# A change to a kernel

A Trainium2 kernel in raw Bass. Each change is traced through the code before it is run; then its result is given, and at the end why.

## The inputs

From the reference program:

~~~python
kernel_name = 'mk_xattn_seq_d4_seqx_r8_2e4dce'
~~~

The reference program's inputs, by name, type and shape:

~~~text
x: float32 [4, 256, 256]
ctx_2048: float32 [4, 256, 256]
mask_BxS2_bf1: bool [4, 256]
L0_xattn_ln1_w: float32 [256]
L0_xattn_ln1_b: float32 [256]
L0_xattn_ln2_w: float32 [256]
L0_xattn_ln2_b: float32 [256]
L0_xattn_maa_x: float32 [256]
L0_xattn_maa_w1: float32 [256, 160]
L0_xattn_maa_w2: float32 [5, 32, 256]
L0_xattn_maa_stack: float32 [5, 256]
L0_xattn_time_decay: float32 [256]
L0_xattn_decay_w1: float32 [256, 64]
L0_xattn_decay_w2: float32 [64, 256]
L0_xattn_faaaa: float32 [32, 8]
L0_xattn_Wr: float32 [256, 256]
L0_xattn_Wk: float32 [256, 256]
L0_xattn_Wv: float32 [256, 256]
L0_xattn_Wg: float32 [256, 256]
L0_xattn_Wo: float32 [256, 256]
L0_xattn_gn_w: float32 [256]
L0_xattn_gn_b: float32 [256]
L0_xattn_ffn_maa_k: float32 [256]
L0_xattn_ffn_maa_r: float32 [256]
L0_xattn_ffn_Wk: float32 [256, 256]
L0_xattn_ffn_Wr: float32 [256, 256]
L0_xattn_ffn_Wv: float32 [256, 256]
L1_xattn_Wq: float32 [256, 256]
L1_xattn_Wk: float32 [256, 256]
L1_xattn_Wv: float32 [256, 256]
L1_xattn_Wo: float32 [256, 256]
L1_xattn_ln_gamma: float32 [256]
L1_xattn_ln_beta: float32 [256]
L1_xattn_gate: float32 [1]
L2_xattn_ln1_w: float32 [256]
L2_xattn_ln1_b: float32 [256]
L2_xattn_ln2_w: float32 [256]
L2_xattn_ln2_b: float32 [256]
L2_xattn_maa_x: float32 [256]
L2_xattn_maa_w1: float32 [256, 160]
L2_xattn_maa_w2: float32 [5, 32, 256]
L2_xattn_maa_stack: float32 [5, 256]
L2_xattn_time_decay: float32 [256]
L2_xattn_decay_w1: float32 [256, 64]
L2_xattn_decay_w2: float32 [64, 256]
L2_xattn_faaaa: float32 [32, 8]
L2_xattn_Wr: float32 [256, 256]
L2_xattn_Wk: float32 [256, 256]
L2_xattn_Wv: float32 [256, 256]
L2_xattn_Wg: float32 [256, 256]
L2_xattn_Wo: float32 [256, 256]
L2_xattn_gn_w: float32 [256]
L2_xattn_gn_b: float32 [256]
L2_xattn_ffn_maa_k: float32 [256]
L2_xattn_ffn_maa_r: float32 [256]
L2_xattn_ffn_Wk: float32 [256, 256]
L2_xattn_ffn_Wr: float32 [256, 256]
L2_xattn_ffn_Wv: float32 [256, 256]
L3_xattn_ln1_scale: float32 [256]
L3_xattn_ln1_offset: float32 [256]
L3_xattn_wq1: float32 [256, 2048]
L3_xattn_bq1: float32 [2048]
L3_xattn_wk1: float32 [256, 2048]
L3_xattn_bk1: float32 [2048]
L3_xattn_wv1: float32 [256, 2048]
L3_xattn_bv1: float32 [2048]
L3_xattn_wo1: float32 [2048, 256]
L3_xattn_bo1: float32 [256]
L3_xattn_bias_k1: float32 [1, 1, 16, 128]
L3_xattn_bias_v1: float32 [1, 1, 16, 128]
L3_xattn_ln2_scale: float32 [256]
L3_xattn_ln2_offset: float32 [256]
L3_xattn_wq2: float32 [256, 2048]
L3_xattn_bq2: float32 [2048]
L3_xattn_wk2: float32 [256, 2048]
L3_xattn_bk2: float32 [2048]
L3_xattn_wv2: float32 [256, 2048]
L3_xattn_bv2: float32 [2048]
L3_xattn_wo2: float32 [2048, 256]
L3_xattn_bo2: float32 [256]
L3_xattn_bias_k2: float32 [1, 1, 16, 128]
L3_xattn_bias_v2: float32 [1, 1, 16, 128]
L3_xattn_ln_mlp_scale: float32 [256]
L3_xattn_ln_mlp_offset: float32 [256]
L3_xattn_w_fc1: float32 [256, 1024]
L3_xattn_b_fc1: float32 [1024]
L3_xattn_w_fc2: float32 [1024, 256]
L3_xattn_b_fc2: float32 [256]
~~~

## The kernel

This version passes the check below. Parts that the changes do not touch are left out, as marked.

~~~python
from contextlib import ExitStack
import concourse.bass as bass
from concourse import mybir
F32 = mybir.dt.float32
F32R = mybir.dt.float32r
U8 = mybir.dt.uint8
ALU = mybir.AluOpType
ACT = mybir.ActivationFunctionType
AX_X = mybir.AxisListType.X
P = 128
B, T, E = 4, 256, 256
NTOK = B * T
C = E // P
TILES = NTOK // P
HALF = 512
S = 8
EPS = 1e-5
# ... lines 18 to 23 left out
W1, W2, DW1, DW2 = 0, 2 * 256, 2 * 256 + 5 * 256, 2 * 256 + 5 * 256 + 2 * 128
WK, WV, WR, WG, WO, FK, FR, FV = (DW2 + 256 + 512 * i for i in range(8))
NW = FV + 512
LN1W, LN1B, LN2W, LN2B, MAAX, STACK, TD, GNW, GNB, FMK, FMR = 0, 2, 4, 6, 8, 10, 20, 22, 24, 26, 28
UCOL = 30
# ... lines 29 to 35 left out
QUARTERS = (0, 2, 1, 3)
def build_program(nc, x_in, ctx_in, mask_in, prev_in, s0_in, const_in, wrk_in, vec_in, veca_in,
                  w1l_in, w3_in, wv_in, rows_in, bv_in, biasv_in, fc1_in, fc2_in, out):
    with ExitStack() as stack:
        def sem(name):
            return stack.enter_context(nc.semaphore(name))
        def sb(name, shape, dt=F32, where=stack):
            return where.enter_context(nc.sbuf_tensor(name, shape, dt))
        X = sb("X", [P, TILES, E])
        XNT = sb("XNT", [P, TILES, E])
        STAT = sb("STAT", [P, TILES, 6])
        MV = sb("MV", [P, TILES, 2])
        VL = sb("VL", [P, TILES])
        VE = sb("VE", [P, TILES])
        CONST = sb("CONST", [P, 3, P])
        IDENT, CENTER, MEAN8 = CONST[:, 0, :], CONST[:, 1, :], CONST[:, 2, :]
        EPSC = sb("EPSC", [P, 1])
        VEC = sb("VEC", [P, 2, NV])
        VECA = sb("VECA", [P, NVA])
        PREV = sb("PREV", [P, 2, TILES])
        S0 = sb("S0", [P, S * S])
        CTh = sb("CTh", [P, C, NTOK], F32R)
        CTl = sb("CTl", [P, C, NTOK], F32R)
        KV1 = sb("KV1", [P, 2, 2048])
        K1 = KV1[:, 0, :].rearrange("p (c t) -> p c t", c=C)
        V1 = KV1[:, 1, :].rearrange("p (m d) -> p m d", m=TILES)
        W1L = sb("W1L", [P, 4, C, E])
        BFC2 = sb("BFC2", [P, E])
        CF = sb("CF", [P, T])
        with ExitStack() as scope:
            AR = sb("AR", [P, 14 * 2048 + 16 + 2056], F32, scope)
            WRK = sb("WRK", [P, NW], F32, scope)
        with ExitStack() as scope:
            Q1h = sb("Q1h", [P, C, NTOK], F32R, scope)
            Q1l = sb("Q1l", [P, C, NTOK], F32R, scope)
# ... lines 71 to 76 left out
            VM = sb("VM", [P, 2, TILES, P], F32, scope)
            ZV = sb("ZV", [P, TILES, D1], F32, scope)
# ... lines 79 to 85 left out
        XT1 = P1R[:, :].rearrange("p (c t) -> p c t", c=C)
        AOT = XT1
        with ExitStack() as scope:
            WQK = sb("WQK", [P, 2, E], F32, scope)
            WV3 = sb("WV3", [P, C, 2 * D3], F32, scope)
            WQKh = sb("WQKh", [P, 2, 2, E], F32R, scope)
            HF = sb("HF", [P, C, NTOK], F32, scope)
            Hh = sb("Hh", [P, C, NTOK], F32R, scope)
# ... lines 94 to 97 left out
            V3h = sb("V3h", [P, TILES, 2 * D3], F32R, scope)
            WQKl = sb("WQKl", [P, 2, 2, E], F32R, scope)
            WVh = sb("WVh", [P, C, 2 * D3], F32R, scope)
            WVl = sb("WVl", [P, C, 2 * D3], F32R, scope)
            Hl = sb("Hl", [P, C, NTOK], F32R, scope)
            WO3 = sb("WO3", [P, E], F32, scope)
            BV = sb("BV", [P, 2 * D3], F32, scope)
            HB = sb("HB", [P, 2, 3], F32, scope)
# ... lines 106 to 108 left out
            V3l = sb("V3l", [P, TILES, 2 * D3], F32R, scope)
# ... lines 110 to 118 left out
            PB = sb("PB", [P, TILES, 32], F32, scope)
# ... lines 120 to 124 left out
        with ExitStack() as scope:
            HM3 = sb("HM3", [P, C, NTOK], F32, scope)
            G3 = sb("G3", [P, FT, NTOK], F32, scope)
        FC1 = W1L[:, :, :, :].rearrange("p w c e -> p (w c e)").rearrange("p (c f) -> p c f", c=C)
# ... lines 129 to 136 left out
        X5 = [fm(2), fm(3), fm(4)]
        KT, VT, RT, WT = (fm(i) for i in (5, 6, 7, 8))
        KS, VS, RS, WS = (fm(i) for i in (9, 10, 11, 12))
        M1 = slot(11).rearrange("p (m t) -> p m t", m=2)
# ... lines 141 to 147 left out
              for i in (0, 1)]
        AS, ATT, SQ, SD, YT = (fm(i) for i in (4, 9, 10, 11, 12))
        XK, XR, KK, KK2, RR, FT1 = (fm(i) for i in (2, 3, 4, 5, 6, 7))
        CRAW = slot(9).rearrange("p (m d) -> p m d", m=TILES)
# ... lines 152 to 160 stand in the diff
        ct_hi, ct_lo, at_ready, k1_proj, k1_out, v1_proj, v1_ready, mask_f, mask_b = (
            sem(n) for n in ("ct_hi", "ct_lo", "at_ready", "k1_proj", "k1_out", "v1_proj",
                             "v1_ready", "mask_f", "mask_b"))
        xn_ready, sx_ready, xmix_ready, m1_ready, m1_tanh, mix_ready, mix_scaled, x5_ready = (
            sem(n) for n in ("xn_ready", "sx_ready", "xmix_ready", "m1_ready", "m1_tanh", "mix_ready",
                             "mix_scaled", "x5_ready"))
        proj_ready, proj_out, decay_e, gate_th, g_ready = (
            sem(n) for n in ("proj_ready", "proj_out", "decay_e", "gate_th", "g_ready"))
        moved = {n: sem(f"moved_{n}") for n in ("w", "k", "v", "r", "a0", "a1")}
# ... lines 170 to 177 stand in the diff
                             "fv_mul"))
        xt_ready, q1_proj, q1_hi, q1_lo, km_hi, km_lo, vm_clear, vm_ready = (
            sem(n) for n in ("xt_ready", "q1_proj", "q1_hi", "q1_lo", "km_hi", "km_lo", "vm_clear", "vm_ready"))
        sc_ready, sc_masked, sc_max, p1_ready, p1_inv, p1_scaled, p1_turned, pt_out, pv_done = (
            sem(n) for n in ("sc_ready", "sc_masked", "sc_max", "p1_ready", "p1_inv", "p1_scaled", "p1_turned",
                             "pt_out", "pv_done"))
        ao_turned, out1_ready = sem("ao_turned"), sem("out1_ready")
        ld_wqk, ld_wo3, ld_wv, ld_bv = (sem(n) for n in ("ld_wqk", "ld_wo3", "ld_wv", "ld_bv"))
        ld_wo, ld_aux, ld_bo, ld_fc1, ld_fc2, ld_bfc2 = (
            sem(n) for n in ("ld_wo", "ld_aux", "ld_bo", "ld_fc1", "ld_fc2", "ld_bfc2"))
        hb_ready = sem("hb_ready")
        h_rows, h_hi, h_lo, wqk_hi, wqk_lo, wo_hi, wo_lo, wv_hi, wv_lo, key_hi, key_lo = (
            sem(n) for n in ("h_rows", "h_hi", "h_lo", "wqk_hi", "wqk_lo", "wo_hi", "wo_lo", "wv_hi", "wv_lo",
                             "key_hi", "key_lo"))
        qk_full, qk_hi, qk_lo, v_full, v_added, v_hi, v_lo, o_full, o_added = (
            sem(n) for n in ("qk_full", "qk_hi", "qk_lo", "v_full", "v_added", "v_hi", "v_lo", "o_full",
                             "o_added"))
        s3_ready, s3_max, s3_shift, p3_ready, p3_inv, p3_scaled, p3_bias, p3_turned, pt3_hi, pt3_lo = (
            sem(n) for n in ("s3_ready", "s3_max", "s3_shift", "p3_ready", "p3_inv", "p3_scaled", "p3_bias",
                             "p3_turned", "pt3_hi", "pt3_lo"))
        c3_ready, c3_hi, c3_lo = sem("c3_ready"), sem("c3_hi"), sem("c3_lo")
        pb_clear, pb_one, aux_ready, waux_out, pb_turned, pbt_out = (
            sem(n) for n in ("pb_clear", "pb_one", "aux_ready", "waux_out", "pb_turned", "pbt_out"))
        hm_ready, fc1_ready, gelu_out, fc2_ready = (
            sem(n) for n in ("hm_ready", "fc1_ready", "gelu_out", "fc2_ready"))
        stored = sem("stored")
# ... lines 204 to 206 left out
        def ln_moments(dve, n, src, pairs):
            tiles = [2 * pair + k for pair in pairs for k in range(2)]
            for m in tiles:
                nc.vector.bn_stats(STAT[:, m, :], src[:, m, :]).then_inc(ln_stats, 1)
            for m in tiles:
                dve.wait_ge(ln_stats, TILES * n + m + 1)
                nc.vector.bn_aggr(MV[:, m, :], STAT[:, m, :]).then_inc(ln_mv, 1)
        def ln_normalise(dve, n, src, pairs, dst=None):
            dst = XNT if dst is None else dst
            for pair in pairs:
                t = slice(2 * pair, 2 * pair + 2)
                dve.wait_ge(ln_root, 4 * n + pair + 1)
                nc.vector.reciprocal(VE[:, t], VL[:, t]).then_inc(ln_inv, 1)
            for pair in pairs:
                dve.wait_ge(ln_inv, 4 * n + pair + 1)
                for m in (2 * pair, 2 * pair + 1):
                    nc.vector.tensor_scalar(dst[:, m, :], src[:, m, :], MV[:, m, 0:1], VE[:, m:m + 1],
                                            ALU.subtract, ALU.mult).then_inc(ln_rows, 1)
        def ln_dve(dve, n, src, pairs):
            ln_moments(dve, n, src, pairs)
            ln_normalise(dve, n, src, pairs)
        def ln_pair(dve, n, pair, x_count):
            dve.wait_ge(x_sum, x_count)
            ln_moments(dve, n, X, [pair])
            if pair % 2:
                ln_normalise(dve, n, X, [pair - 1, pair])
        def ln_act(act, n, pairs=(0, 1, 2, 3)):
            for pair in pairs:
                t = slice(2 * pair, 2 * pair + 2)
                act.wait_ge(ln_mv, TILES * n + 2 * pair + 2)
                nc.scalar.activation(VL[:, t], MV[:, t, 1], ACT.Sqrt, bias=EPSC[:, 0:1]).then_inc(ln_root, 1)
        def turn(pe, src, c, hf, where):
            for k in range(4):
                last = nc.tensor.transpose(banks[where[2 * c + hf]][:, k * P:(k + 1) * P],
                                           src[:, 4 * hf + k, c * P:(c + 1) * P], IDENT)
            last.then_inc(turned, 1)
        def ln_turn(pe, n, where, halves=(0, 1)):
            for hf in halves:
                pe.wait_ge(ln_rows, TILES * n + 4 * hf + 4)
                for c in range(C):
                    turn(pe, XNT, c, hf, where)
        LOW, HIGH, SPARE = (0, 1, 2, 3), (4, 5, 6, 7), (0, 1, 2, 4)
        TURN_ORDER = [(c, hf) for hf in range(2) for c in range(C)]
# ... lines 250 to 265 left out
        def products(case, s):
# ... lines 267 to 272 left out
            else:
# ... lines 274 to 277 left out
                return [(*x, PRODUCT_BANKS[(at + k + m) % 4], (before + line)[k + m]) for m, x in enumerate(todo)]
            return [(*x, PRODUCT_BANKS[(at + m) % 4], (before + line)[m]) for m, x in enumerate(todo)]
# ... lines 280 to 292 left out
            with eng.Fori(8 * a + 1, 8 * a + 7) as i:
                pair(i, "steady")
            pair(8 * a + 7, "last")
        def lagged(case, s, lag):
# ... lines 297 to 308 stand in the diff
                    sp.wait_ge(ready, n0 + 2 * hf + 2)
                    for b in (2 * hf, 2 * hf + 1):
                        for c in range(C):
                            p0 = 32 * b + 16 * c
# ... lines 313 to 318 stand in the diff
                    sp.wait_ge(aux_ready, 1)
                    load_aux(1)
                    load_output_bias(0)
                sp.wait_ge(att_out, 4 * (li + 1))
                for b in range(B):
                    for c in range(C):
# ... lines 325 to 328 left out
            sp.dma_start(MU8[:, :], mask_in.to_broadcast([P, B * T])).then_inc(ld_mask, 16)
            sp.dma_start(WRK[:, :], wrk_in[1]).then_inc(ld_wrk, 16)
# ... lines 331 to 390 left out
            for pair in range(4):
                sp.wait_ge(x_sum, 22 + pair)
                sp.dma_start(out.rearrange("b (h p) d -> p (b h) d", p=P)[:, 2 * pair:2 * pair + 2, :],
                             X[:, 2 * pair:2 * pair + 2, :]).then_inc(stored, 16)
            sp.wait_ge(stored, 64)
        @block.tensor
        def _(pe):
            def proj(bank, w, col, rhs, hf, m=0, stride=E):
                for c in range(C):
                    last = nc.tensor.matmul(banks[bank][:, :], w[:, col + stride * c + P * m:col + stride * c + P * m + P],
                                            rhs[:, 4 * c + 2 * hf:4 * c + 2 * hf + 2, :], start=(c == 0),
                                            stop=(c == C - 1))
                return last
            def rows(bank, w, rhs, pair):
                for k in range(2):
                    m = 2 * pair + k
                    for c in range(C):
                        last = nc.tensor.matmul(banks[bank][:, k * E:(k + 1) * E],
                                                rhs[:, 4 * c + m // 2, (m % 2) * P:(m % 2) * P + P],
# ... lines 410 to 416 stand in the diff
            def context_rows():
                pe.wait_ge(ln_rows, 2 * TILES)
                for c, hf in TURN_ORDER:
                    turn(pe, XNC, c, hf, LOW)
            def audio_keys(q):
                if q == 0:
                    pe.wait_ge(ld_w1l, 16)
                pe.wait_ge(at_ready, 4)
                proj(4 + q, W1L[:, 1, :, :].rearrange("p c e -> p (c e)"), 0, AT, q % 2, q // 2).then_inc(k1_proj, 1)
# ... lines 426 to 432 left out
                    last = nc.tensor.matmul(banks[bank][0:32, 0:E], BVD[:, h, :], WOALL[:, h, :], start=(h == 0),
                                            stop=(h == H3 - 1))
                last.then_inc(aux_ready, 1)
            def rwkv(li, lns, where):
                if li == 0:
# ... lines 438 to 450 stand in the diff
                        c, hf = q // 2, q % 2
                        if n:
                            pe.wait_ge(mix_scaled, 20 * li + 4 * n + i - 3)
                        else:
                            pe.wait_ge(m1_tanh, 4 * li + 2 * hf + 2)
                        nc.tensor.matmul(banks[q][:, :], WRK[:, W2 + 256 * j + P * c:W2 + 256 * j + P * c + P],
                                         M1[:, j // 4, hf * HALF:(hf + 1) * HALF], start=True,
                                         stop=True).then_inc(mix_ready, 1)
                def project(n, col):
                    for i, q in enumerate(QUARTERS):
                        pe.wait_ge(x5_ready, 20 * li + 4 * n + 2 * (q % 2) + 2)
                        if n == 1:
                            pe.wait_ge(decay_e, 4 * li + i + 1)
                        else:
# ... lines 465 to 471 stand in the diff
                mix(2)
                pe.wait_ge(proj_out, 18 * li + 2)
                for q in QUARTERS:
                    c, hf = q // 2, q % 2
                    nc.tensor.matmul(banks[4 + q][:, :], WRK[:, DW2 + P * c:DW2 + P * c + P],
                                     DT[:, hf * HALF:(hf + 1) * HALF], start=True, stop=True).then_inc(proj_ready, 1)
# ... lines 478 to 491 left out
                for n, k in enumerate((0, 1, 2, 3, 4, 5, "bonus", 6, 7)):
# ... lines 493 to 520 left out
                for q in QUARTERS:
# ... lines 522 to 526 left out
                    nc.tensor.matmul(banks[4 + q][:, :], CENTER, ATT[:, 4 * c + 2 * hf:4 * c + 2 * hf + 2, :],
                                     start=True, stop=True).then_inc(centered, 1)
                for i, q in enumerate(QUARTERS):
                    c, hf = q // 2, q % 2
                    pe.wait_ge(squared, 4 * li + i + 1)
                    nc.tensor.matmul(banks[q][:, :], MEAN8, SQ[:, 4 * c + 2 * hf:4 * c + 2 * hf + 2, :],
                                     start=True, stop=True).then_inc(gvar, 1)
                for pair in range(4):
                    pe.wait_ge(y_ready, 4 * li + 2 * (pair // 2) + 2)
                    rows(QUARTERS[pair], WRK[:, WO:WO + 512], YT, pair).then_inc(wo_ready, 1)
                ln_turn(pe, lns[1], HIGH)
                for q in QUARTERS:
# ... lines 539 to 541 left out
                    proj(4 + q, WRK, FK, XK, q % 2, q // 2).then_inc(fk_ready, 1)
                for what, pair in (("r", 0), ("v", 0), ("r", 1), ("r", 2), ("v", 1), ("r", 3), ("v", 2), ("v", 3)):
                    if what == "r":
                        pe.wait_ge(xkr_ready, 8 * li + 4 + 2 * (pair // 2) + 2)
                        rows(pair, WRK[:, FR:FR + 512], XR, pair).then_inc(fr_ready, 1)
                    else:
                        pe.wait_ge(fk_pos, 4 * (li + 1))
                        pe.wait_ge(fk_sq, 4 * (li + 1))
                        rows(4 + pair, WRK[:, FV:FV + 512], KK2, pair).then_inc(fv_ready, 1)
            def unit_scores(i, j, c):
# ... lines 552 to 556 left out
                for tt in range(2):
                    qs = slice((2 * b + tt) * P, (2 * b + tt) * P + P)
                    ks = slice(b * T, (b + 1) * T)
                    for n, (q, k) in enumerate(((Q1h, KMh), (Q1h, KMl), (Q1l, KMh))):
# ... lines 561 to 585 left out
            def audio():
                pe.wait_ge(fr_th, 4)
                for c, hf in TURN_ORDER:
                    pe.wait_ge(x_sum, 6 + 2 * hf)
                    turn(pe, X, c, hf, LOW)
                pe.wait_ge(xt_ready, 4)
                for q in range(4):
                    proj(4 + q, W1L[:, 0, :, :].rearrange("p c e -> p (c e)"), 0,
# ... lines 594 to 603 left out
                for c in range(C):
# ... lines 605 to 623 left out
            def product(I, kind, n, bank, before, prologue=False):
# ... lines 625 to 630 left out
                elif kind == "qk":
# ... lines 632 to 634 left out
                    for c in range(C):
                        cs, ts = slice(c * D3, (c + 1) * D3), slice(hf * HALF, (hf + 1) * HALF)
                        last = three(banks[bank][:, :], WQKh[:, pr, w, cs], WQKl[:, pr, w, cs], rh[:, c, ts],
                                     rl[:, c, ts], c == 0, c == C - 1)
                    last.then_inc(qk_full, 1)
                elif kind == "v":
                    pe.wait_ge(wv_lo, I + n // 4 + 1)
                    for k in range(2):
                        for c in range(C):
                            ts = slice((2 * (n % 4) + k) * P, (2 * (n % 4) + k + 1) * P)
                            last = three(banks[bank][:, k * 2 * D3:(k + 1) * 2 * D3], CTh[:, c, ts], CTl[:, c, ts],
                                         WVh[:, c, :], WVl[:, c, :], c == 0, c == C - 1)
                    last.then_inc(v_full, 1)
                else:
# ... lines 649 to 656 left out
                    for tt in range(2):
                        ts = slice((2 * (n % 4) + tt) * P, (2 * (n % 4) + tt + 1) * P)
# ... lines 659 to 664 left out
            def scores3(I, s):
# ... lines 666 to 669 left out
                for tt in range(2):
                    if not (isinstance(G, int) and G < 1):
                        pe.wait_ge(p3_ready, 2 * G - 1 + tt)
                    ts = slice((2 * b + tt) * P, (2 * b + tt + 1) * P)
# ... lines 674 to 685 left out
            def values3(I, s):
                G, b, ds_ = 8 * I + s, s % 4, slice((s // 4 % 2) * D3, (s // 4 % 2 + 1) * D3)
# ... lines 688 to 712 left out
            for a in range(2):
# ... lines 714 to 727 left out
                for hf, x in enumerate(first[3:]):
# ... lines 729 to 743 left out
            for hf in range(2):
                for f in range(FT):
# ... lines 746 to 748 left out
                    for c in range(C):
                        last = nc.tensor.matmul(banks[4 + n % 4][:, :], FC1[:, c, f * P:(f + 1) * P],
                                                HM3[:, c, hf * HALF:(hf + 1) * HALF], start=(c == 0),
                                                stop=(c == C - 1))
# ... lines 753 to 763 left out
        def _(act):
# ... lines 765 to 770 left out
            def context():
                for i, (c, hf) in enumerate(TURN_ORDER):
                    act.wait_ge(turned, 4 + i + 1)
                    nc.scalar.copy(CTh[:, c, hf * HALF:(hf + 1) * HALF], banks[4 + 2 * c + hf][:, :]).then_inc(ct_hi, 1)
            def context_rows():
                for i, (c, hf) in enumerate(TURN_ORDER):
                    act.wait_ge(turned, 8 + i + 1)
                    nc.scalar.activation(AT[:, 4 * c + 2 * hf:4 * c + 2 * hf + 2, :],
                                         banks[2 * c + hf][:, :].rearrange("p (b t) -> p b t", b=2), ACT.Identity,
                                         scale=VECA[:, G1 + c:G1 + c + 1],
                                         bias=VECA[:, B1 + c:B1 + c + 1]).then_inc(at_ready, 1)
            def audio_keys(q):
                act.wait_ge(k1_proj, q + 1)
                nc.scalar.copy(K1[:, q // 2, (q % 2) * HALF:(q % 2 + 1) * HALF], banks[4 + q][:, :]).then_inc(k1_out, 1)
# ... lines 785 to 787 left out
                               banks[4 + pair][:, :].rearrange("p (m d) -> p m d", m=2)).then_inc(v1_ready, 1)
            def shifted_rows(li, n_ln, n_turn, w, b, prev, where):
                if n_ln:
                    ln_act(act, n_ln, (0, 1))
# ... lines 792 to 798 stand in the diff
                                         banks[where[2 * c + hf]][:, :].rearrange("p (b t) -> p b t", b=2),
                                         ACT.Identity, scale=lnw(li, w, c), bias=lnw(li, b, c)).then_inc(xn_ready, 1)
            def take(q, dst, func=ACT.Copy, sem_=None, **kw):
                c, hf = q // 2, q % 2
                return nc.scalar.activation(dst[:, 4 * c + 2 * hf:4 * c + 2 * hf + 2, :],
                                            banks[4 + q][:, :].rearrange("p (b t) -> p b t", b=2), func, **kw)
            def bias_rows(a, bank):
                act.wait_ge(aux_ready, a + 1)
# ... lines 807 to 819 stand in the diff
                                         ACT.Tanh).then_inc(proj_out, 1)
                for i, q in enumerate(QUARTERS):
                    act.wait_ge(proj_ready, 22 * li + 2 + i + 1)
                    take(q, WT, ACT.Exp, bias=lnw(li, TD, q // 2)).then_inc(proj_out, 1)
                for i, q in enumerate(QUARTERS):
                    act.wait_ge(proj_out, 18 * li + 2 + i + 1)
                    v = WT[:, 4 * (q // 2) + 2 * (q % 2):4 * (q // 2) + 2 * (q % 2) + 2, :]
                    nc.scalar.activation(v, v, ACT.Exp, scale=-1.0).then_inc(decay_e, 1)
                for n, dst in ((1, KT), (2, VT), (3, RT)):
                    for i, q in enumerate(QUARTERS):
                        act.wait_ge(proj_ready, 22 * li + 2 + 4 * n + i + 1)
                        take(q, dst).then_inc(proj_out, 1)
                for i, q in enumerate(QUARTERS):
                    act.wait_ge(proj_ready, 22 * li + 18 + i + 1)
                    take(q, TH, ACT.Tanh, scale=0.5).then_inc(gate_th, 1)
# ... lines 835 to 843 left out
                for k in range(S):
                    nc.scalar.activation(RK[:, k, :], RS[:, k, :], ACT.Copy,
                                         scale=VEC[:, li, UCOL + k:UCOL + k + 1]).then_inc(coef_ru, 1)
# ... lines 847 to 857 left out
                for q in range(2):
                    act.wait_ge(summed, 9 * (li + 1))
                    nc.scalar.copy(AS[:, 2 * q:2 * q + 2, :],
                                   banks[q][:, :].rearrange("p (b t) -> p b t", b=2)).then_inc(att_out, 1)
                if li == 0:
                    for pair in range(4):
# ... lines 864 to 870 stand in the diff
                for i, q in enumerate(QUARTERS):
# ... lines 872 to 884 stand in the diff
                    wv_high(0)
                for i, q in enumerate(QUARTERS):
                    act.wait_ge(fk_pos, 4 * li + i + 1)
                    c, hf = q // 2, q % 2
                    sl = slice(4 * c + 2 * hf, 4 * c + 2 * hf + 2)
                    nc.scalar.activation(KK2[:, sl, :], KK[:, sl, :], ACT.Square).then_inc(fk_sq, 1)
                for pair in range(4):
                    act.wait_ge(fr_ready, 4 * li + pair + 1)
                    nc.scalar.activation(RR[:, 2 * pair:2 * pair + 2, :],
                                         banks[pair][:, :].rearrange("p (b t) -> p b t", b=2), ACT.Tanh,
                                         scale=0.5).then_inc(fr_th, 1)
            def audio():
                for i, (c, hf) in enumerate(TURN_ORDER):
                    act.wait_ge(turned, 16 + i + 1)
                    nc.scalar.copy(XT1[:, c, hf * HALF:(hf + 1) * HALF], banks[2 * c + hf][:, :]).then_inc(xt_ready, 1)
                nc.scalar.activation(GT[:, :], VECA[:, GATE:GATE + 1], ACT.Tanh).then_inc(gate_done, 1)
                for q in range(4):
                    act.wait_ge(q1_proj, q + 1)
                    nc.scalar.copy(Q1h[:, q // 2, (q % 2) * HALF:(q % 2 + 1) * HALF], banks[4 + q][:, :]).then_inc(q1_hi, 1)
                def weights(i, j):
                    g = 8 * i + j
                    act.wait_ge(sc_max, g + 1)
                    for tt in range(2):
                        last = nc.scalar.activation(P1[:, j % 4, tt, :], P1[:, j % 4, tt, :], ACT.Exp,
                                                    scale=D1 ** -0.5, bias=NS1[:, g_par(j), tt:tt + 1],
# ... lines 910 to 926 left out
                take_turned(8, -2)
                take_turned(8, -1)
                for q in range(4):
                    act.wait_ge(pv_done, 4 * H1 - 2 + 2 * (q % 2) if q >= 2 else 2 * H1)
# ... lines 931 to 938 stand in the diff
            def wo_high(H, par):
                act.wait_ge(ld_wo3, 16 * (H + 1))
                if not (isinstance(H, int) and H < 2):
                    act.wait_ge(o_full, 4 * H - 4)
# ... lines 943 to 947 left out
            def take_high(I, kind, n, bank, before):
                if kind == "qk":
# ... lines 950 to 952 left out
                    if n % 2 == 0:
                        nc.scalar.activation(Q3h[:, pr, hf * HALF:(hf + 1) * HALF], banks[bank][:, :], ACT.Identity,
                                             bias=HB[:, pr, 0:1]).then_inc(qk_hi, 1)
                    else:
                        nc.scalar.activation(K3h[:, pr, 2 * hf:2 * hf + 2, 0:T],
                                             banks[bank][:, :].rearrange("p (b t) -> p b t", b=2), ACT.Identity,
                                             bias=HB[:, pr, 1:2]).then_inc(qk_hi, 1)
# ... lines 960 to 970 left out
            def weights3(I, s):
# ... lines 972 to 976 left out
                for tt in range(2):
                    nc.scalar.activation(P3[:, s % 2, tt, 0:T + 1], banks[tt][:, 0:T + 1], ACT.Exp,
                                         scale=D3 ** -0.5, bias=NS3[:, s % 2, tt:tt + 1],
# ... lines 980 to 1011 left out
            for a in range(2):
                if a == 0:
                    ln_act(act, 5, (0, 1))
                def h_row(i):
                    c, hf = TURN_ORDER[i]
                    act.wait_ge(turned, 28 + 4 * a + i + 1)
                    v = slice(hf * HALF, (hf + 1) * HALF)
                    nc.scalar.activation(HF[:, c, v], banks[SPARE[2 * c + hf]][:, :], ACT.Identity,
                                         scale=VECA[:, LN3 + 4 * a + c:LN3 + 4 * a + c + 1],
                                         bias=VECA[:, LN3 + 4 * a + 2 + c:LN3 + 4 * a + 3 + c]).then_inc(h_rows, 1)
                def h_high(i):
                    c, hf = TURN_ORDER[i]
                    v = slice(hf * HALF, (hf + 1) * HALF)
# ... lines 1025 to 1033 left out
                if a == 0:
                    ln_act(act, 5, (2, 3))
# ... lines 1036 to 1050 left out
                ln_act(act, 6 + a, [0])
                take_high(I, *ends[2])
                context_high(I, 7)
                ln_act(act, 6 + a, [1, 2, 3])
            for i, (c, hf) in enumerate(TURN_ORDER):
                act.wait_ge(turned, 36 + i + 1)
                nc.scalar.activation(HM3[:, c, hf * HALF:(hf + 1) * HALF], banks[SPARE[2 * c + hf]][:, :], ACT.Identity,
                                     scale=VECA[:, LN3 + 8 + c:LN3 + 9 + c],
                                     bias=VECA[:, LN3 + 10 + c:LN3 + 11 + c]).then_inc(hm_ready, 1)
            for n in range(2 * FT):
                hf, f = n // FT, n % FT
                act.wait_ge(fc1_ready, n + 1)
                nc.scalar.activation(G3[:, f, hf * HALF:(hf + 1) * HALF], banks[4 + n % 4][:, :], ACT.Gelu,
                                     bias=VECA[:, BFC1 + f:BFC1 + f + 1]).then_inc(gelu_out, 1)
        @block.vector
        def _(dve):
# ... lines 1067 to 1080 stand in the diff
                                            ALU.subtract).then_inc(ct_lo, 1)
            def add_rows(sem_, n0, where):
                for pair in range(4):
                    dve.wait_ge(sem_, n0 + pair + 1)
                    nc.vector.tensor_tensor(X[:, 2 * pair:2 * pair + 2, :],
                                            banks[where[pair]][:, :].rearrange("p (m d) -> p m d", m=2),
                                            X[:, 2 * pair:2 * pair + 2, :], ALU.add).then_inc(x_sum, 1)
            def token_shift(li, second, first_mix):
                for i, (c, hf) in enumerate(TURN_ORDER):
                    v = slice(4 * c + 2 * hf, 4 * c + 2 * hf + 2)
                    dve.wait_ge(xn_ready, 10 * li + 5 * second + i + 2)
                    nc.vector.tensor_tensor(SX[:, v, :], XN[:, v, 0:T], XN[:, v, 1:T + 1],
                                            ALU.subtract).then_inc(sx_ready, 1)
                    dve.wait_ge(sx_ready, 8 * li + 4 * second + i + 1)
                    first_mix(v, c)
            def rwkv(li, n_ln, xs, next_ln=None):
# ... lines 1097 to 1110 stand in the diff
                        dve.wait_ge(mix_ready, 20 * li + 4 * n + i + 1)
                        if n == 3:
                            dve.wait_ge(proj_ready, 22 * li + 2)
                        if n == 4:
                            dve.wait_ge(proj_ready, 22 * li + 10)
                        nc.vector.scalar_tensor_tensor(X5[n % 3][:, v, :],
# ... lines 1117 to 1134 left out
                for i, q in enumerate(QUARTERS):
                    c, hf = q // 2, q % 2
                    v = slice(4 * c + 2 * hf, 4 * c + 2 * hf + 2)
# ... lines 1138 to 1155 left out
                for q in (2, 3):
                    dve.wait_ge(summed, 9 * (li + 1))
                    nc.vector.tensor_copy(AS[:, 2 * q:2 * q + 2, :],
                                          banks[q][:, :].rearrange("p (b t) -> p b t", b=2)).then_inc(att_out, 1)
# ... lines 1160 to 1165 stand in the diff
                                                   ALU.mult).then_inc(gnorm, 1)
                    dve.wait_ge(gnorm, 4 * li + i + 1)
                    nc.vector.scalar_tensor_tensor(YT[:, v, :], YT[:, v, :], lnw(li, GNB, c), G2[:, v, :], ALU.add,
                                                   ALU.mult).then_inc(y_ready, 1)
                for pair in range(4):
                    v = slice(2 * pair, 2 * pair + 2)
                    dve.wait_ge(wo_ready, 4 * li + pair + 1)
                    nc.vector.scalar_tensor_tensor(X[:, v, :], banks[QUARTERS[pair]][:, :].rearrange("p (m d) -> p m d", m=2),
                                                   0.5, X[:, v, :], ALU.mult, ALU.add).then_inc(x_sum, 1)
                    ln_pair(dve, n_ln, pair, xs + pair + 1)
# ... lines 1176 to 1178 left out
                token_shift(li, 1, key_mix)
                for c, hf in TURN_ORDER:
                    v = slice(4 * c + 2 * hf, 4 * c + 2 * hf + 2)
                    nc.vector.scalar_tensor_tensor(XR[:, v, :], SX[:, v, :], lnw(li, FMR, c),
                                                   XN[:, v, 1:T + 1], ALU.mult, ALU.add).then_inc(xkr_ready, 1)
                for i, q in enumerate(QUARTERS):
                    c, hf = q // 2, q % 2
                    v = slice(4 * c + 2 * hf, 4 * c + 2 * hf + 2)
# ... lines 1187 to 1192 left out
                for pair in range(4):
                    v = slice(2 * pair, 2 * pair + 2)
# ... lines 1195 to 1200 left out
                    nc.vector.scalar_tensor_tensor(X[:, v, :], FT1[:, v, :], 0.5, X[:, v, :], ALU.mult,
# ... lines 1202 to 1204 left out
            def audio():
                dve.wait_ge(ld_mask, 16)
# ... lines 1207 to 1222 left out
                def keys_low(h, par, c, hf):
                    v = slice(hf * HALF, (hf + 1) * HALF)
# ... lines 1225 to 1229 left out
                def body(i, c, c_next, last=False):
                    for j in range(8):
# ... lines 1232 to 1254 left out
                        nc.vector.reciprocal(RI1[:, g_par(j), :], RS1[:, g_par(j), :]).then_inc(p1_inv, 1)
# ... lines 1256 to 1258 left out
                for q in range(4):
                    v = slice((q % 2) * HALF, (q % 2 + 1) * HALF)
# ... lines 1261 to 1264 left out
                for c in range(C):
# ... lines 1266 to 1269 left out
                dve.wait_ge(gate_done, 1)
                for pair in range(4):
                    dve.wait_ge(out1_ready, pair + 1)
                    nc.vector.scalar_tensor_tensor(X[:, 2 * pair:2 * pair + 2, :],
                                                   banks[pair][:, :].rearrange("p (m d) -> p m d", m=2),
# ... lines 1275 to 1281 stand in the diff
            def take_low(I, kind, n, bank, before):
                if kind == "qk":
                    pr, hf = (n // 4) % 2, (n // 2) % 2
                    dve.wait_ge(qk_hi, 8 * I + (PLACE[n] if n < 4 else n) + 1)
                    if n % 2 == 0:
                        v = slice(hf * HALF, (hf + 1) * HALF)
# ... lines 1288 to 1291 left out
                    else:
                        v = slice(2 * hf, 2 * hf + 2)
# ... lines 1294 to 1307 left out
                else:
                    v = slice(2 * (n % 4), 2 * (n % 4) + 2)
                    dve.wait_ge(o_full, 8 * I + n + 1)
                    nc.vector.tensor_tensor(X[:, v, :], banks[bank][:, :].rearrange("p (m d) -> p m d", m=2),
                                            X[:, v, :], ALU.add).then_inc(o_added, 1)
# ... lines 1313 to 1326 left out
            def invert(I, s):
                dve.wait_ge(p3_ready, 16 * I + 2 * s + 2)
                nc.vector.reciprocal(RI3[:, s % 2, :], RS3[:, s % 2, :]).then_inc(p3_inv, 1)
# ... lines 1330 to 1334 left out
            def context_low(I, s):
                pr, v = (s // 4) % 2, slice((s % 4) * T, (s % 4 + 1) * T)
                dve.wait_ge(c3_hi, 8 * I + s + 1)
                nc.vector.tensor_tensor(C3l[:, pr, v], banks[4][:, 0:T], C3h[:, pr, v].bitcast(F32),
                                        ALU.subtract).then_inc(c3_lo, 1)
# ... lines 1340 to 1344 left out
            for a in range(2):
                def pair(I, case):
                    final = isinstance(I, int) and I == 15
                    for s in range(8):
# ... lines 1349 to 1367 left out
                        if lagged(case, s, 2):
                            context_low(I, s - 2)
# ... lines 1370 to 1391 left out
                def h_low(i):
                    c, hf = TURN_ORDER[i]
                    dve.wait_ge(h_hi, 4 * a + i + 1)
                    v = slice(hf * HALF, (hf + 1) * HALF)
# ... lines 1396 to 1408 left out
                def moments(k):
                    dve.wait_ge(o_added, 8 * I + 5 + k)
                    ln_moments(dve, 6 + a, X, [k])
# ... lines 1412 to 1414 left out
                context_low(I, 6)
                moments(0)
                ln_normalise(dve, 6 + a, X, [0])
                take_low(I, *ends[1])
                context_low(I, 7)
                moments(1)
                take_low(I, *ends[3])
                ln_normalise(dve, 6 + a, X, [1])
                moments(2)
                take_low(I, *ends[4])
                ln_normalise(dve, 6 + a, X, [2])
                moments(3)
                ln_normalise(dve, 6 + a, X, [3])
            dve.wait_ge(ln_rows, 64)
            dve.wait_ge(ld_bfc2, 16)
            nc.vector.tensor_tensor(X[:, :, :], X[:, :, :], BFC2[:, :].unsqueeze(1).to_broadcast([P, TILES, E]),
# ... lines 1431 to 1434 left out
        def _(pool):
            def rwkv(li):
                for n in range(5):
                    for i, q in enumerate(QUARTERS):
                        c, hf = q // 2, q % 2
                        v = slice(4 * c + 2 * hf, 4 * c + 2 * hf + 2)
                        pool.wait_ge(mix_scaled, 20 * li + 4 * n + i + 1)
                        nc.gpsimd.tensor_tensor(X5[n % 3][:, v, :], X5[n % 3][:, v, :], XN[:, v, 1:T + 1],
# ... lines 1443 to 1458 left out
            def audio():
# ... lines 1460 to 1462 left out
                def scale(i, j):
# ... lines 1464 to 1467 left out
                with pool.Fori(0, 8) as i:
                    for j in range(8):
                        scale(i, j)
# ... lines 1471 to 1490 left out
            def scale(I, s):
# ... lines 1492 to 1587 left out
~~~

## The check

Each version is built for the chip and then run in the instruction-level simulator with its race detector on. The run must end, and the outputs must be finite and agree with the reference within bounds. A version can fail by a data race, a semaphore race, a deadlock, NaN or inf, wrong values, a read of memory that it has not written, or a refusal by the build. The simulator fills memory that was never written with NaN and refuses most reads of bytes that still belong to an earlier tile.

## Change 1, to the kernel above

~~~diff
--- before.py
+++ after.py
@@ -152,9 +152,9 @@
         AT = fm(2)
         XNC = V1
         banks = [stack.enter_context(nc.psum_tensor(f"bank{i}", [P, 512], F32)) for i in range(8)]
-        ld_x, ld_c, ld_small, ld_wrk, ld_w1l, ld_mask = (sem(n) for n in (
-            "ld_x", "ld_c", "ld_small", "ld_wrk", "ld_w1l", "ld_mask"))
-        eps_set, gate_done = sem("eps_set"), sem("gate_done")
+        ld_x0, ld_x1, ld_mixes, ld_c, ld_small, ld_wrk, ld_w1l, ld_mask = (sem(n) for n in (
+            "ld_x0", "ld_x1", "ld_mixes", "ld_c", "ld_small", "ld_wrk", "ld_w1l", "ld_mask"))
+        eps_set, root_table, gate_done = sem("eps_set"), sem("root_table"), sem("gate_done")
         ln_stats, ln_mv, ln_root, ln_inv, ln_rows = (sem(n) for n in ("ln_stats", "ln_mv", "ln_root", "ln_inv", "ln_rows"))
         turned = sem("turned")
         x_sum = sem("x_sum")
@@ -170,8 +170,8 @@
         coef_ru, coef_rk, coef_sum, coef_ready, bonus_ready, state0, outer_dve, outer_pool, scanned, read_out, summed = (
             sem(n) for n in ("coef_ru", "coef_rk", "coef_sum", "coef_ready", "bonus_ready", "state0", "outer_dve", "outer_pool",
                              "scanned", "read_out", "summed"))
-        att_out, centered, squared, gvar, glog, ginv, gnorm, y_ready, wo_ready = (
-            sem(n) for n in ("att_out", "centered", "squared", "gvar", "glog", "ginv", "gnorm", "y_ready",
+        att_out, centered, squared, gvar, gdev, ginv, gnorm, y_ready, wo_ready = (
+            sem(n) for n in ("att_out", "centered", "squared", "gvar", "gdev", "ginv", "gnorm", "y_ready",
                              "wo_ready"))
         xkr_ready, fk_ready, fk_pos, fk_sq, fr_ready, fr_th, fv_ready, fv_mul = (
             sem(n) for n in ("xkr_ready", "fk_ready", "fk_pos", "fk_sq", "fr_ready", "fr_th", "fv_ready",
@@ -297,12 +297,15 @@
             return not (case == "first" and s < lag)
         @block.sync
         def _(sp):
-            sp.dma_start(X[:, :, :], x_in.rearrange("b (h p) d -> p (b h) d", p=P)).then_inc(ld_x, 16)
+            for hf, loaded in enumerate((ld_x0, ld_x1)):
+                sp.dma_start(X[:, 4 * hf:4 * hf + 4, :],
+                             x_in.rearrange("b (h p) d -> p (b h) d", p=P)[:, 4 * hf:4 * hf + 4, :]).then_inc(loaded, 16)
             for dst, src in ((CONST[:, :, :], const_in), (VEC[:, :, :], vec_in), (VECA[:, :], veca_in),
                              (PREV[:, :, :], prev_in), (S0[:, :], s0_in)):
                 sp.dma_start(dst, src).then_inc(ld_small, 16)
+            sp.dma_start(WRK[:, 0:DW1], wrk_in[0, :, 0:DW1]).then_inc(ld_mixes, 16)
             sp.dma_start(CRAW, ctx_in.rearrange("b (h p) d -> p (b h) d", p=P)).then_inc(ld_c, 16)
-            sp.dma_start(WRK[:, :], wrk_in[0]).then_inc(ld_wrk, 16)
+            sp.dma_start(WRK[:, DW1:NW], wrk_in[0, :, DW1:NW]).then_inc(ld_wrk, 16)
             sp.dma_start(W1L[:, :, :, :], w1l_in).then_inc(ld_w1l, 16)
             def to_scan(src, dst, name, ready, n0):
                 for hf in range(2):
@@ -313,6 +316,8 @@
                             sp.dma_start(dst[p0:p0 + 16, :, :], src[:, 4 * c + b, :]).then_inc(moved[name], 16)
             def rwkv_moves(li):
                 to_scan(WT, WS, "w", decay_e, 4 * li)
+                if li == 0:
+                    sp.wait_ge(ln_rows, 2 * TILES)
                 for n, (src, dst, name) in enumerate(((KT, KS, "k"), (VT, VS, "v"), (RT, RS, "r"))):
                     to_scan(src, dst, name, proj_out, 18 * li + 6 + 4 * n)
                 if li == 1:
@@ -410,7 +415,6 @@
                                                 w[:, c * E:(c + 1) * E], start=(c == 0), stop=(c == C - 1))
                 return last
             def context():
-                pe.wait_ge(ld_small, 80)
                 pe.wait_ge(ld_c, 16)
                 for c, hf in TURN_ORDER:
                     turn(pe, CRAW, c, hf, HIGH)
@@ -438,13 +442,12 @@
                     pe.wait_ge(ld_small, 80)
                 ln_turn(pe, lns[0], where)
                 if li == 0:
-                    context()
-                pe.wait_ge(ld_wrk, 16 * (li + 1))
+                    pe.wait_ge(ld_mixes, 16)
+                else:
+                    pe.wait_ge(ld_wrk, 32)
                 for i, q in enumerate(QUARTERS):
                     pe.wait_ge(xmix_ready, 4 * li + 2 * (q % 2) + 2)
-                    if li == 0:
-                        pe.wait_ge(ct_lo, 2 * (q % 2) + 2)
-                    proj(4 + q, WRK, W1, X5[2], q % 2, q // 2).then_inc(m1_ready, 1)
+                    proj(where[q], WRK, W1, X5[2], q % 2, q // 2).then_inc(m1_ready, 1)
                 def mix(n):
                     j = MIX[n]
                     for i, q in enumerate(QUARTERS):
@@ -465,7 +468,12 @@
                             pe.wait_ge(proj_out, 18 * li + 2 + 4 * (n - 1) + i + 1)
                         proj(4 + q, WRK, col, X5[n % 3], q % 2, q // 2).then_inc(proj_ready, 1)
                 mix(0)
+                if li == 0:
+                    context()
                 mix(1)
+                if li == 0:
+                    pe.wait_ge(ld_wrk, 16)
+                    pe.wait_ge(ct_lo, 4)
                 for hf in range(2):
                     pe.wait_ge(x5_ready, 20 * li + 2 * hf + 2)
                     proj(4 + hf, WRK, DW1, X5[0], hf, 0, P).then_inc(proj_ready, 1)
@@ -792,7 +800,7 @@
                 act.wait_ge(turned, 4 * n_turn + 1)
                 nc.scalar.copy(XN[:, :, 0], PREV[:, prev, :]).then_inc(xn_ready, 1)
                 for i, (c, hf) in enumerate(TURN_ORDER):
-                    if i == 2 and n_ln:
+                    if i == 2:
                         ln_act(act, n_ln, (2, 3))
                     act.wait_ge(turned, 4 * n_turn + i + 1)
                     nc.scalar.activation(XN[:, 4 * c + 2 * hf:4 * c + 2 * hf + 2, 1:T + 1],
@@ -807,13 +815,13 @@
                 nc.scalar.copy(WAUX[a], banks[bank][0:32, 0:E]).then_inc(waux_out, 1)
             def rwkv(li, lns, turns, where):
                 shifted_rows(li, lns[0], turns[0], LN1W, LN1B, 1, where)
+                for i, q in enumerate(QUARTERS):
+                    act.wait_ge(m1_ready, 4 * li + i + 1)
+                    nc.scalar.activation(M1[:, q // 2, (q % 2) * HALF:(q % 2 + 1) * HALF], banks[where[q]][:, :],
+                                         ACT.Tanh).then_inc(m1_tanh, 1)
                 if li == 0:
                     context()
                     ln_act(act, 1)
-                for i, q in enumerate(QUARTERS):
-                    act.wait_ge(m1_ready, 4 * li + i + 1)
-                    nc.scalar.activation(M1[:, q // 2, (q % 2) * HALF:(q % 2 + 1) * HALF], banks[4 + q][:, :],
-                                         ACT.Tanh).then_inc(m1_tanh, 1)
                 for hf in range(2):
                     act.wait_ge(proj_ready, 22 * li + hf + 1)
                     nc.scalar.activation(DT[:, hf * HALF:(hf + 1) * HALF], banks[4 + hf][:, :],
@@ -864,7 +872,7 @@
                         audio_values(pair)
                 else:
                     bias_rows(1, 7)
-                nc.scalar.activation(VL[:, 0:1], EPSC[:, 0:1], ACT.Ln)
+                nc.scalar.activation(VL[:, 0:1], EPSC[:, 0:1], ACT.Sqrt)
                 for i, q in enumerate(QUARTERS):
                     act.wait_ge(centered, 4 * li + i + 1)
                     take(q, SQ, ACT.Square).then_inc(squared, 1)
@@ -872,13 +880,8 @@
                     c, hf = q // 2, q % 2
                     v = slice(4 * c + 2 * hf, 4 * c + 2 * hf + 2)
                     act.wait_ge(gvar, 4 * li + i + 1)
-                    nc.scalar.activation(SD[:, v, :], banks[q][:, :].rearrange("p (b t) -> p b t", b=2), ACT.Ln,
-                                         bias=EPSC[:, 0:1]).then_inc(glog, 1)
-                for i, q in enumerate(QUARTERS):
-                    c, hf = q // 2, q % 2
-                    v = slice(4 * c + 2 * hf, 4 * c + 2 * hf + 2)
-                    act.wait_ge(glog, 4 * li + i + 1)
-                    nc.scalar.activation(SD[:, v, :], SD[:, v, :], ACT.Exp, scale=-0.5).then_inc(ginv, 1)
+                    nc.scalar.activation(SD[:, v, :], banks[q][:, :].rearrange("p (b t) -> p b t", b=2), ACT.Sqrt,
+                                         bias=EPSC[:, 0:1]).then_inc(gdev, 1)
                 shifted_rows(li, lns[1], turns[1], LN2W, LN2B, 0, HIGH)
                 if li == 1:
                     qk_high(0, 0)
@@ -931,8 +934,10 @@
                     nc.scalar.copy(AOT[:, q // 2, (q % 2) * HALF:(q % 2 + 1) * HALF],
                                    banks[4 + q][:, :]).then_inc(ao_turned, 1)
             act.wait_ge(eps_set, 1)
+            nc.scalar.activation(VL[:, 0:1], EPSC[:, 0:1], ACT.Sqrt).then_inc(root_table, 1)
+            act.wait_ge(root_table, 1)
+            ln_act(act, 0, (0, 1))
             act.wait_ge(ld_small, 80)
-            ln_act(act, 0)
             rwkv(0, (0, 2), (0, 3), LOW)
             audio()
             rwkv(1, (3, 4), (5, 6), HIGH)
@@ -1067,14 +1072,8 @@
             def head_biases(H, par):
                 nc.vector.tensor_scalar(HB[:, par, :], VECA[:, BQ:HMASK].rearrange("p (w h) -> p w h", w=3)
                                         [:, :, bass.ds(H, 1)], 1.0, None, ALU.mult).then_inc(hb_ready, 1)
-            def context():
-                nc.vector.memset(EPSC[:, :], EPS).then_inc(eps_set, 1)
-                dve.wait_ge(ld_x, 16)
-                ln_dve(dve, 0, X, range(4))
-                dve.wait_ge(ld_c, 16)
-                ln_moments(dve, 1, CRAW, range(4))
-            def context_low(half):
-                for i, (c, hf) in list(enumerate(TURN_ORDER))[2 * half:2 * half + 2]:
+            def context_low():
+                for i, (c, hf) in enumerate(TURN_ORDER):
                     dve.wait_ge(ct_hi, i + 1)
                     v = slice(hf * HALF, (hf + 1) * HALF)
                     nc.vector.tensor_tensor(CTl[:, c, v], banks[4 + 2 * c + hf][:, :], CTh[:, c, v].bitcast(F32),
@@ -1097,14 +1096,15 @@
                 def maa_mix(v, c):
                     nc.vector.scalar_tensor_tensor(X5[2][:, v, :], SX[:, v, :], lnw(li, MAAX, c),
                                                    XN[:, v, 1:T + 1], ALU.mult, ALU.add).then_inc(xmix_ready, 1)
-                def maa_mix_first(v, c):
-                    maa_mix(v, c)
-                    if c == C - 1:
-                        context_low(v.start % 4 // 2)
-                token_shift(li, 0, maa_mix if li else maa_mix_first)
+                token_shift(li, 0, maa_mix)
                 if li == 0:
-                    ln_normalise(dve, 1, CRAW, range(4), XNC)
+                    dve.wait_ge(ld_c, 16)
+                    ln_moments(dve, 1, CRAW, range(4))
                 for n in range(5):
+                    if li == 0 and n == 1:
+                        context_low()
+                    if li == 0 and n == 3:
+                        ln_normalise(dve, 1, CRAW, range(4), XNC)
                     for i, q in enumerate(QUARTERS):
                         c, hf = q // 2, q % 2
                         v = slice(4 * c + 2 * hf, 4 * c + 2 * hf + 2)
@@ -1160,6 +1160,8 @@
                 for i, q in enumerate(QUARTERS):
                     c, hf = q // 2, q % 2
                     v = slice(4 * c + 2 * hf, 4 * c + 2 * hf + 2)
+                    dve.wait_ge(gdev, 4 * li + i + 1)
+                    nc.vector.reciprocal(SD[:, v, :], SD[:, v, :]).then_inc(ginv, 1)
                     dve.wait_ge(ginv, 4 * li + i + 1)
                     nc.vector.scalar_tensor_tensor(YT[:, v, :], banks[4 + q][:, :].rearrange("p (b t) -> p b t", b=2),
                                                    lnw(li, GNW, c), SD[:, v, :], ALU.mult,
@@ -1275,7 +1277,10 @@
                                                    GT[:, 0:1], X[:, 2 * pair:2 * pair + 2, :], ALU.mult,
                                                    ALU.add).then_inc(x_sum, 1)
                     ln_pair(dve, 3, pair, 8 + pair + 1)
-            context()
+            nc.vector.memset(EPSC[:, :], EPS).then_inc(eps_set, 1)
+            for hf, loaded in enumerate((ld_x0, ld_x1)):
+                dve.wait_ge(loaded, 16)
+                ln_dve(dve, 0, X, (2 * hf, 2 * hf + 1))
             rwkv(0, 2, 0)
             audio()
             rwkv(1, 4, 12, next_ln=5)
~~~

### Trace

1. The hunks in order.
   - Semaphores: `ld_x` splits into `ld_x0`/`ld_x1`, and `ld_mixes` and `root_table` are new.
   - `glog` becomes `gdev`.
   - SP: X arrives in two halves of 4 tiles. WRK arrives as columns 0:DW1 (`ld_mixes`) and DW1:NW (`ld_wrk`).
   - `rwkv_moves(0)` gains a wait on `ln_rows` 16.
   - PE `context()` loses its `ld_small` wait.
   - PE `rwkv`: `context()` moves between mix(0) and mix(1). The first projection goes to `banks[where[q]]`. `ld_wrk` 16 and `ct_lo` 4 are awaited before DW1.
   - ACT `shifted_rows`: pairs 2,3 are also handled for n_ln = 0.
   - ACT `rwkv`: the M1 tanh comes before `context()` and reads `where[q]`.
   - ACT group norm: Ln/Exp becomes Sqrt.
   - ACT start: a preload of Sqrt into VL[:,0:1], then `ln_act(0,(0,1))`, then `ld_small`.
   - DVE: `context_low` runs at n==1, context moments follow the token shift, and context normalise runs at n==3. A reciprocal of SD is added. The start runs LN 0 by halves.

2. X halves. `X[:, 4*hf:4*hf+4, :]` covers tiles 0-3 on `ld_x0` and 4-7 on `ld_x1`, each 16. DVE waits `loaded` 16 and then runs `ln_dve` on pairs (0,1), later (2,3). Each semaphore carries one DMA, so no partial counts mix. The source slice splits the merged (b h) dim, as `out` does. PE reads X only behind `x_sum`.

3. LN 0 hand-over: can it lock?
   - DVE hf 0: `ln_mv` reaches 4. ACT pairs 0 and 1 need `ln_mv` 2 and 4 and bring `ln_root` to 2. DVE normalises, so `ln_rows` = 4.
   - PE hf 0 waits `ln_rows` 4 and brings `turned` to 2.
   - ACT takes i=0,1 at `turned` 1 and 2. At i=2 it runs `ln_act(0,(2,3))`, needing `ln_mv` 6 and 8.
   - DVE second half needs only `ld_x1` to give those, then `ln_root` 3 and 4, then `ln_rows` 8. PE turns hf 1 and ACT ends at `turned` 4.

   No cycle exists. For n_ln = 0 pairs 0,1 come from the start code and are not repeated, because `if n_ln:` guards them.

4. The preload writes VL[:,0:1] after `eps_set`, and `act.wait_ge(root_table, 1)` precedes the real VL write. DVE reads VL only behind `ln_root`. EPSC is written by the memset before either read.

5. Small constants. Who orders VEC for DVE, which has no `ld_small` wait in the printed lines? `token_shift` waits `xn_ready`, and ACT does `act.wait_ge(ld_small, 80)` before any XN write. PE waits `ld_small` 80 at the head of `rwkv(0)`, so IDENT is covered for the later `context()`.

6. WRK. DW1 = 512 + 1280 = 1792. W1 uses 0:512 and W2 512:1792, all inside the first DMA. DW1, DW2, WK and the rest lie in the second, and `pe.wait_ge(ld_wrk, 16)` stands before DW1. For li=1 the whole-tensor load brings `ld_wrk` to 32, matching the new `else`. The waits before that load that are left out are unchanged.

7. First projection in LOW banks. q = 2c+hf, so where[q] = q, the bank of the transposed rows for (c,hf).
   - q=0: `xmix_ready` 2 needs both c of hf 0, hence `xn_ready` for banks 0 and 2, which ACT has finished reading. q=2 is the same.
   - q=1 and q=3 need 4, so all four reads are finished.
   - mix(0) writes banks[0] after `m1_tanh` 2, which covers the tanh of quarters 0 and 2. q=1 and q=3 need 4.

   No engine shares a bank there. For li=1, HIGH gives 4+q as before.

8. Context in HIGH banks. Nothing printed used 4..7 before, since M1 left them. PE turns bring `turned` to 5..8, ACT waits 4+i+1, and DVE reads each bank after `ct_hi` i+1. The next PE write there is DW1 into banks 4 and 5, then DW2 into 4..7. `pe.wait_ge(ct_lo, 4)` stands ahead of both, and mix(1) uses only banks 0..3.

9. Cycle check around `ct_lo`.
   - PE order: mix(0), context, mix(1), wait `ct_lo` 4.
   - DVE order: token shift, context moments, n=0, `context_low`, n=1.
   - mix(1) needs `mix_scaled` 1..4, from DVE n=0, and n=0 needs mix(0) only.
   - `context_low` needs `ct_hi`, from ACT after the M1 tanh and the PE turns.
   - ACT `ln_act(1)` needs `ln_mv` 10..16, from moments already ahead of n=0.
   - DVE n=3 normalise needs `ln_root` 5..8, from ACT ahead of the DT tanh.

   Every wait points backwards, with no cycle.

10. CRAW lives longer. It is slot 9, and KS = fm(9) is written by the K moves. Does a K move overtake the DVE read at n==3? `sp.wait_ge(ln_rows, 2 * TILES)` stands after the W move (slot 12) and before K. `ln_rows` 16 is given by the eighth context normalise. The PE turns of CRAW precede it through `turned`, `ct_hi` and `context_low`. DVE n=3 does not depend on K moves. ATT, also slot 9, comes after the scan. Lines 141 to 147, which name further slots, are left out, so another alias of slot 9 cannot be checked.

11. LN scratch. MV for n=1 is written after DVE awaited `ln_root` 1..4, so ACT's MV reads are over. VL for n=1 is written by ACT after `ln_mv` 10 and up, later than the n=0 reciprocals that DVE awaited through `ln_inv`. LN 2 moments come after n=3 on DVE, so the counts 16 then 24 keep their order. The destination XNC = V1 is read by PE behind `ln_rows` 16, and audio values overwrite it later.

12. Dummy Sqrt in `rwkv` writes VL[:,0:1]. At li=0, is DVE's read at n==3 ordered before it? `context_rows` waits `ln_rows` 16, its turns feed `turned` 9..12, and ACT awaits those for `at_ready` before the audio rows there. The call site is left out, but the `audio_values` loop on ACT stands before the dummy. The order also holds through `summed`: the scan needs K moves, which need `ln_rows` 16.

13. Group norm. ACT writes SD = sqrt(var+eps) and increments `gdev`. DVE waits 4*li+i+1, inverts in place into `ginv`, and awaits 4*li+i+1 before the product. That equals exp(-0.5 ln(.)), and SD is SBUF F32, legal for both engines. DVE's banks[4+q] read follows `gvar`, hence `squared`, so ACT has left that bank. PE `wo` rows at pairs 0,1 need `y_ready` 2, which implies `gdev` 2, freeing banks 0 and 2; pairs 2,3 need 4, freeing 1 and 3. The Trainium skill's ScalarE page gives Sqrt a loose table budget but a measured error of 58 ULP, harmless here.

14. Weighing. Semaphores grow by three. No fault was found. The riskiest new access is the late DVE read of CRAW under KS, closed by `sp.wait_ge(ln_rows, 2 * TILES)`. Next is the M1 projection into LOW banks, closed by `xmix_ready` and `m1_tanh`. The residual risk is an unseen slot alias or a left-out use of a renamed semaphore. The forecast is a pass.

Verdict before the run: it passes the check (chance of passing: 86 in 100).

### Result

The version passed the check.

## Why change 1 passed

A near version failed with a semaphore race:

~~~text
SemaphoreRace: DVE (I-5980) waits for semaphore $100 ld_x >= 16, which can be met by SP (I-52) (incremented it to 16) and also by SP (I-53) (incremented it to 32): on hardware the wait may pass after either.
~~~

From that version to this one (the hunks that bear on the fault; 3 others are left out):

~~~diff
--- before.py
+++ after.py
@@ -153,7 +153,7 @@
         XNC = V1
         banks = [stack.enter_context(nc.psum_tensor(f"bank{i}", [P, 512], F32)) for i in range(8)]
-        ld_x, ld_c, ld_small, ld_wrk, ld_w1l, ld_mask = (sem(n) for n in (
-            "ld_x", "ld_c", "ld_small", "ld_wrk", "ld_w1l", "ld_mask"))
-        eps_set, gate_done = sem("eps_set"), sem("gate_done")
+        ld_x0, ld_x1, ld_mixes, ld_c, ld_small, ld_wrk, ld_w1l, ld_mask = (sem(n) for n in (
+            "ld_x0", "ld_x1", "ld_mixes", "ld_c", "ld_small", "ld_wrk", "ld_w1l", "ld_mask"))
+        eps_set, root_table, gate_done = sem("eps_set"), sem("root_table"), sem("gate_done")
         ln_stats, ln_mv, ln_root, ln_inv, ln_rows = (sem(n) for n in ("ln_stats", "ln_mv", "ln_root", "ln_inv", "ln_rows"))
         turned = sem("turned")
@@ -298,11 +298,11 @@
         @block.sync
         def _(sp):
-            for hf in range(2):
+            for hf, loaded in enumerate((ld_x0, ld_x1)):
                 sp.dma_start(X[:, 4 * hf:4 * hf + 4, :],
-                             x_in.rearrange("b (h p) d -> p (b h) d", p=P)[:, 4 * hf:4 * hf + 4, :]).then_inc(ld_x, 16)
+                             x_in.rearrange("b (h p) d -> p (b h) d", p=P)[:, 4 * hf:4 * hf + 4, :]).then_inc(loaded, 16)
             for dst, src in ((CONST[:, :, :], const_in), (VEC[:, :, :], vec_in), (VECA[:, :], veca_in),
                              (PREV[:, :, :], prev_in), (S0[:, :], s0_in)):
                 sp.dma_start(dst, src).then_inc(ld_small, 16)
-            sp.dma_start(WRK[:, 0:DW1], wrk_in[0, :, 0:DW1]).then_inc(ld_wrk, 16)
+            sp.dma_start(WRK[:, 0:DW1], wrk_in[0, :, 0:DW1]).then_inc(ld_mixes, 16)
             sp.dma_start(CRAW, ctx_in.rearrange("b (h p) d -> p (b h) d", p=P)).then_inc(ld_c, 16)
             sp.dma_start(WRK[:, DW1:NW], wrk_in[0, :, DW1:NW]).then_inc(ld_wrk, 16)
@@ -1275,6 +1279,6 @@
                     ln_pair(dve, 3, pair, 8 + pair + 1)
             nc.vector.memset(EPSC[:, :], EPS).then_inc(eps_set, 1)
-            for hf in range(2):
-                dve.wait_ge(ld_x, 16 * (hf + 1))
+            for hf, loaded in enumerate((ld_x0, ld_x1)):
+                dve.wait_ge(loaded, 16)
                 ln_dve(dve, 0, X, (2 * hf, 2 * hf + 1))
             rwkv(0, 2, 0)
~~~

X now arrives in two DMAs from SP, with no wait between them. That is where the change could most easily have broken. DVE runs `dve.wait_ge(loaded, 16)` and then `ln_dve(dve, 0, X, (2 * hf, 2 * hf + 1))`. The pair `(ld_x0, ld_x1)` gives each half its own semaphore, so 16 on `ld_x0` can come only from the DMA of tiles 0 to 3, and 16 on `ld_x1` only from that of tiles 4 to 7.

The near version incremented one `ld_x` from both DMAs and waited `16 * (hf + 1)`. The message says that the wait for 16 can be met by I-52 or I-53. These are likely the first and second half of X. If increments of the second helped to fill the count, DVE could run `bn_stats` on tiles 0 to 3 before all of them had landed.

The rule behind the message: a wait must not be satisfiable by an increment that it did not count, unless that increment is ordered after the wait or after the increments that it counted. The Trainium skill's page "DMA: Bandwidth & Descriptors" supports it for the chip. A DMA's 16 is the sum of up to 16 engines that finish independently, so two DMAs in flight on one semaphore can fill a count together, and that page asks for one semaphore per in-flight slot. Stale tiles in the near version are not run.

The trace in hindsight. The forecast was right. Step 2 decided the tied risk: "Each semaphore carries one DMA, so no partial counts mix." Step 14 nonetheless ranked the late CRAW read first, and that is also closed, by `sp.wait_ge(ln_rows, 2 * TILES)`. Recounts agree: DW1 = 512 + 1280 = 1792, `ln_rows` 8 + 8 = 16, three added semaphores. Step 10 left open other aliases of slot 9, step 6 the waits before the second WRK load, and step 12 rested partly on an unprinted call site. The pass settles these for the simulator only.

To carry over. When one load is split into several DMAs so that a consumer can start on the first part, check that each intermediate wait is on a semaphore that only that part's DMA increments, or that any DMA that the wait does not count increments it only after that wait or after the increments that the wait counts. A threshold of 16 on a semaphore shared by two DMAs in flight does not say which part has landed.
